# A change to a kernel

A Trainium2 kernel in raw Bass for eight cores. Each change is traced through the code before it is run; then its result is given, and at the end why.

## The inputs

The reference program's inputs, by name, type and shape, before any split over the cores:

~~~text
L0_attn_hidden_states: float32 [8, 2048, 2048]
L0_attn_slope_rate: float32 [16, 1, 1]
L0_attn_w_qkv: float32 [6144, 2048]
L0_attn_w_gate: float32 [2048, 2048]
L0_attn_w_out: float32 [2048, 2048]
L0_attn_norm_w: float32 [2048]
L0_ffn_pweight: float32 [2048, 2048, 4]
L0_ffn_nweight: float32 [2048, 2048, 4]
L0_ffn_exps: float32 [4]
L0_ffn_bexps: float32 [4]
L0_ffn_mask_weight: float32 [4]
L0_ffn_scale: float32 [1]
L0_ffn_pbias: float32 [2048, 4]
L0_ffn_nbias: float32 [2048, 4]
L0_ffn_biasscale: float32 [1]
~~~

## The kernel

This version passes the check below.

~~~python
import contextlib
import numpy as np
import concourse.bass as bass
import concourse.mybir as mybir
from concourse.bass_utils import run_bass_kernel_spmd
F32 = mybir.dt.float32
BF16 = mybir.dt.bfloat16
I32 = mybir.dt.int32
AF = mybir.ActivationFunctionType
ALU = mybir.AluOpType
NCORES = 8
T = 2048
D = 2048
NH = 16
HD = 128
NTT = T // 128
NFC = D // 128
NTG = T // 512
NBITS = 4
NW = 5
NX = 5
NHEADG = NH * 16
NG = NFC * NTG
_CO = {}
_off = 0
for _name, _w in [("id", 128), ("rampq", 128), ("idx", 128), ("tri", 128), ("rampk", 1),
                  ("slope", NH), ("pb2", NH * NBITS), ("nb2", NH * NBITS), ("exps", NBITS),
                  ("mw", NBITS), ("bexps", NBITS), ("scale", 1), ("bscale", 1)]:
    _CO[_name] = (_off, _off + _w)
    _off += _w
CW = _off
def make_groups():
    groups = []
    for tg in range(NTG):
        groups += [("v", 0, 4 * tg + i) for i in range(4)]
        groups += [(kind, 0, tg) for kind in ("k", "q", "gate")]
    for h in range(1, NH):
        groups += [("k", h, tg) for tg in range(NTG)]
        if h % 4 == 0:
            groups += [("v", h, tt) for tt in range(NTT)]
        groups += [(kind, h, tg) for kind in ("q", "gate") for tg in range(NTG)]
    groups += [("F", 0, tg) for tg in range(NTG)]
    for fc in range(NFC):
        if fc + 1 < NFC:
            groups += [("F", fc + 1, tg) for tg in range(NTG)]
        groups += [("O", fc, tg) for tg in range(NTG)]
    return groups
GROUPS = make_groups()
INDEX = {g: G for G, g in enumerate(GROUPS)}
def make_slabs():
    slabs = []
    for kind, h, i in GROUPS:
        if i == 0:
            if kind != "v":
                slabs.append((kind, h, 0, INDEX[kind, h, NTG - 1]))
            elif h > 0:
                slabs += [("v", h, part, INDEX["v", h, NTT - 1]) for part in range(4)]
    return slabs
SLABS = make_slabs()
SLAB_OF = {slab[:3]: w for w, slab in enumerate(SLABS)}
BASE = [0 if h == 0 else INDEX["k", h, 0] for h in range(NH)]
def is_ffn(w):
    return SLABS[w][0] == "F"
def nth_in_slot(w):
    return sum(1 for v in range(w % NW, w + 1, NW) if is_ffn(v) == is_ffn(w))
def make_order():
    order = {G: [] for G in range(len(GROUPS))}
    for tt in range(2, NTT):
        order[INDEX["v", 0, tt] - 2].append(("x", tt, 0))
    place = []
    for h in range(NH):
        if h == 0:
            at = dict(k=(13, 27), kv=(15, 16, 28, 29), sc=(16, 17, 25, 29), o=(23, 24, 30, 31),
                      ss=(25, 26, 32, 33))
        elif h % 4 == 0:
            at = dict(k=(2, 4), kv=(10, 14, 18, 22), sc=(23, 24, 25, 26), o=(25, 26, 27, 28),
                      ss=(27, 28, 29, 30))
        else:
            at = dict(k=(2, 4), kv=(5, 6, 7, 8), sc=(7, 8, 9, 10), o=(9, 10, 11, 12),
                      ss=(11, 12, 13, 14))
        for rank, kind in enumerate(("k", "kv", "o", "sc", "ss")):
            for c, s in enumerate(at[kind]):
                place.append((BASE[h] + s, rank, h, c, kind))
    for G, _, h, c, kind in sorted(place):
        order[G].append((kind, h, c))
    pieces = []
    for h in range(1, NH):
        if h == 1:
            starts = (1, 4)
        elif h % 4 == 0:
            starts = (-4, -1, 2, 5, 8, 11, 14, 17)
        elif h in (2, 6, 9, 11, 14):
            starts = (-4, -1, 2, 5)
        else:
            starts = (-4, -1, 2)
        pieces += [BASE[h] + s for s in starts]
    for u, G in enumerate(pieces):
        order[G].append(("wt", u, 0))
        order[G + 1].append(("wt", u, 1))
        order[G + 2].append(("wc", u, 0))
        order[G + 3].append(("wc", u, 1))
    for g in range(NTG):
        order[NHEADG + 6].append(("rb", g, 0))
    return order, pieces
def build_program():
    nc = bass.Bass("TRN2", target_bir_lowering=False)
    def din(name, shape):
        return nc.dram_tensor(name, list(shape), F32, kind="ExternalInput").ap()
    x_ap = din("x", (T, D))
    xT_ap = din("xT", (D, T))
    wproj_ap = din("wproj", (NH, 3, 128, NFC * 128))
    wv_ap = din("wv", (NH // 4, 4, 128, NFC * 128))
    wout_ap = din("wout", (NFC, 128, NH * 128))
    pn_ap = din("pn", (NFC, 4, 128, 4096))
    consts_ap = din("consts", (128, CW))
    normw_ap = din("normw", (128, NH))
    outT_ap = nc.dram_tensor("outT", [D, T], F32, kind="ExternalOutput").ap()
    wffn_dram = nc.dram_tensor("wffn_scr", [NFC, 128, NFC * 128], BF16, kind="Internal").ap()
    es = contextlib.ExitStack()
    def sb(stack, name, shape, dtype):
        return stack.enter_context(nc.sbuf_tensor(name, list(shape), dtype))
    def ps(name):
        return es.enter_context(nc.psum_tensor(name, [128, 512], F32))
    pP = [ps(f"pP{i}") for i in range(3)]
    pKV = ps("pKV")
    pSC = ps("pSC")
    pO = ps("pO")
    pSS = ps("pSS")
    pX = [pO[:].bitcast(BF16), pSS[:].bitcast(BF16)]
    pRB = [pKV, pSC, pO, pKV]
    id_bf = sb(es, "id_bf", (128, 128), BF16)
    ones_w = sb(es, "ones_w", (128, 224), BF16)
    biasW = sb(es, "biasW", (128, NFC), F32)
    normw = sb(es, "normw_sb", (128, NH), F32)
    kdec = sb(es, "kdec", (128, NH), F32)
    bd = sb(es, "bd", (128, NH), F32)
    cpos = sb(es, "cpos", (128, NBITS), F32)
    xnT = sb(es, "xnT", (128, NFC * T), BF16)
    wsl = [sb(es, f"wsl{i}", (128, NFC * 128), BF16) for i in range(NW)]
    csb = sb(es, "csb", (128, CW), F32)
    nslope = sb(es, "nslope", (128, NH), F32)
    krel = sb(es, "krel", (128, NH), F32)
    sgm = sb(es, "sgm", (128, NBITS), F32)
    btmp = sb(es, "btmp", (128, NH * NBITS), F32)
    bcnt = sb(es, "bcnt", (128, NFC), F32)
    bacc = sb(es, "bacc", (128, NFC), F32)
    babs = sb(es, "babs", (128, NFC), F32)
    bsgn = sb(es, "bsgn", (128, NFC), F32)
    mv = sb(es, "mv", (128, NTT * 2), F32)
    y_c = sb(es, "y_c", (128, NTT), F32)
    r_c = sb(es, "r_c", (128, NTT), F32)
    t_c = sb(es, "t_c", (128, NTT), F32)
    esA = contextlib.ExitStack()
    sb(esA, "heads0to3", (128, 4 * T), BF16)
    xtile = [sb(esA, f"xtile{i}", (128, D), F32) for i in range(NX)]
    xntok = [sb(esA, f"xntok{i}", (128, D), BF16) for i in range(2)]
    esA.close()
    O_sb = sb(es, "O_sb", (128, NH * T), BF16)
    esH = contextlib.ExitStack()
    pnr = [sb(esH, f"pnr{i}", (128, 4096), BF16) for i in range(2)]
    wv0 = [pnr[i // 2][:, (i % 2) * 2048:(i % 2 + 1) * 2048] for i in range(4)]
    wst = [sb(esH, f"wst{i}", (128, 512), BF16) for i in range(2)]
    wacc = sb(esH, "wacc", (128, 512), F32)
    bns = wacc[:, 0:NTT * 24]
    k_td = sb(esH, "k_td", (128, T), BF16)
    k_dim = sb(esH, "k_dim", (128, T), BF16)
    q_dim = sb(esH, "q_dim", (128, T), BF16)
    gate = sb(esH, "gate", (128, T), BF16)
    kv_bf = sb(esH, "kv_bf", (128, T), BF16)
    qdec_all = sb(esH, "qdec_all", (128, NH * 128), BF16)
    mask_all = sb(esH, "mask_all", (128, NH * 128), BF16)
    sT = [sb(esH, f"sT{i}", (128, 512), BF16) for i in range(2)]
    kv_f = sb(esH, "kv_f", (128, 512), F32)
    sq = [sb(esH, f"sq{i}", (128, 512), BF16) for i in range(2)]
    esH.close()
    esD = contextlib.ExitStack()
    xT_fc = [sb(esD, f"xT_fc{i}", (128, T), F32) for i in range(2)]
    g_t = [sb(esD, f"g_t{i}", (128, 512), BF16) for i in range(2 * NTG)]
    sel_f = sb(esD, "sel_f", (128, 512), F32)
    rv = sb(esD, "rv", (128, 512), F32)
    ry = sb(esD, "ry", (128, 512), F32)
    rt = sb(esD, "rt", (128, 512), F32)
    rsq_rep = sb(esD, "rsq_rep", (128, T), F32)
    s1 = [sb(esD, f"s1_{i}", (128, 512), F32) for i in range(2)]
    outb = [sb(esD, f"outb{i}", (128, 512), F32) for i in range(4)]
    esD.close()
    def cc(name):
        a, b = _CO[name]
        return csb[:, a:b]
    semstack = contextlib.ExitStack()
    def sem(name):
        return semstack.enter_context(nc.semaphore(name))
    d_cst = sem("d_cst")
    d_nw = sem("d_nw")
    d_v0 = sem("d_v0")
    d_x = [sem(f"d_x{i}") for i in range(NX)]
    d_w = [sem(f"d_w{i}") for i in range(NW)]
    d_wf = [sem(f"d_wf{i}") for i in range(NW)]
    d_pn = [sem(f"d_pn{i}") for i in range(2)]
    d_kt = [sem(f"d_kt{i}") for i in range(2)]
    d_wst = [sem(f"d_wst{i}") for i in range(2)]
    d_xT = [sem(f"d_xT{i}") for i in range(2)]
    d_out = [sem(f"d_out{i}") for i in range(4)]
    pe_x = sem("pe_x")
    pe_proj = sem("pe_proj")
    pe_kv = sem("pe_kv")
    pe_sc = sem("pe_sc")
    pe_o = sem("pe_o")
    pe_ss = sem("pe_ss")
    pe_rb = sem("pe_rb")
    v_own = sem("v_own")
    v_id = sem("v_id")
    v_ramp = sem("v_ramp")
    v_clip = sem("v_clip")
    v_bias = sem("v_bias")
    v_mv = sem("v_mv")
    v_xn = sem("v_xn")
    v_tr = sem("v_tr")
    v_kv = sem("v_kv")
    v_kvb = sem("v_kvb")
    v_sT = sem("v_sT")
    v_q = sem("v_q")
    v_gate = sem("v_gate")
    v_og = sem("v_og")
    v_w = sem("v_w")
    v_ry = sem("v_ry")
    v_rsq = sem("v_rsq")
    v_mulr = sem("v_mulr")
    v_mulg = sem("v_mulg")
    v_fin = sem("v_fin")
    g_own = sem("g_own")
    g_rstd = sem("g_rstd")
    a_dec = sem("a_dec")
    a_sgm = sem("a_sgm")
    a_bias = sem("a_bias")
    a_xev = sem("a_xev")
    a_proj = sem("a_proj")
    a_sq = sem("a_sq")
    a_pn = sem("a_pn")
    a_rb = sem("a_rb")
    a_rt = sem("a_rt")
    order, pieces = make_order()
    def ones_at(g):
        return ones_w[:, 96 - 32 * g:224 - 32 * g]
    def wait_bank(e, G):
        kind, a, b = GROUPS[G]
        if kind == "gate":
            e.wait_ge(v_gate, 4 * a + b + 1)
        elif kind == "F":
            e.wait_ge(a_proj, NHEADG + 4 * a + b + 1)
        elif kind == "O":
            e.wait_ge(v_mulr, 4 * a + b + 1)
        else:
            e.wait_ge(a_proj, G + 1)
    def wait_slab(e, w):
        if is_ffn(w):
            e.wait_ge(d_wf[w % NW], 16 * nth_in_slot(w))
        else:
            e.wait_ge(d_w[w % NW], 16 * nth_in_slot(w))
    def tensor_program(e):
        def x_transposes(tt):
            e.wait_ge(v_xn, tt + 1)
            if tt > 0:
                e.wait_ge(a_xev, 2 * tt)
            for half in range(2):
                for s in range(8):
                    fc = half * 8 + s
                    i = e.transpose(pX[half][:, s * 128:(s + 1) * 128],
                                    xntok[tt % 2][:, fc * 128:(fc + 1) * 128], id_bf[:])
                i.then_inc(pe_x, 1)
        def attention(kind, h, c):
            vt = h * T
            if kind == "kv":
                e.wait_ge(v_tr, 2 * h + 1 + c // 2)
                if 4 * h + c > 0:
                    e.wait_ge(v_kv, 4 * h + c)
                for i in range(4):
                    j = 4 * c + i
                    r = e.matmul(pKV[:, i * 128:(i + 1) * 128], k_td[:, j * 128:(j + 1) * 128],
                                 O_sb[:, vt + j * 128:vt + (j + 1) * 128], start=True, stop=True)
                r.then_inc(pe_kv, 1)
            elif kind == "sc":
                if 4 * h + c > 0:
                    e.wait_ge(v_sT, 4 * h + c)
                for i in range(4):
                    j = 4 * c + i
                    r = e.matmul(pSC[:, i * 128:(i + 1) * 128], k_dim[:, j * 128:(j + 1) * 128],
                                 q_dim[:, j * 128:(j + 1) * 128], start=True, stop=True)
                r.then_inc(pe_sc, 1)
            elif kind == "o":
                e.wait_ge(v_q, 4 * h + c + 1)
                if h == 0 and c == 0:
                    e.wait_ge(a_xev, 2 * NTT)
                if h == 0 and c >= 2:
                    e.wait_ge(v_kvb, c + 1)
                if 4 * h + c > 0:
                    e.wait_ge(v_og, 4 * h + c)
                for i in range(4):
                    j = 4 * c + i
                    if j > 0:
                        e.matmul(pO[:, i * 128:(i + 1) * 128], kv_bf[:, (j - 1) * 128:j * 128],
                                 q_dim[:, j * 128:(j + 1) * 128], start=True, stop=False)
                    r = e.matmul(pO[:, i * 128:(i + 1) * 128],
                                 O_sb[:, vt + j * 128:vt + (j + 1) * 128],
                                 sT[c % 2][:, i * 128:(i + 1) * 128], start=(j == 0), stop=True)
                r.then_inc(pe_o, 1)
            else:
                e.wait_ge(a_sq, 4 * h + c + 1)
                e.matmul(pSS[:], ones_at(c), sq[c % 2][:], start=(h == 0 and c == 0),
                         stop=(h == NH - 1 and c == 3)).then_inc(pe_ss, 1)
        e.wait_ge(v_id, 1)
        x_transposes(0)
        x_transposes(1)
        for G, (kind, a, b) in enumerate(GROUPS):
            if kind == "v":
                if a == 0:
                    e.wait_ge(a_xev, 2 * (b + 1))
                    if b == 0:
                        e.wait_ge(d_v0, 64)
                    slabs = wv0
                else:
                    w = SLAB_OF["v", a, 0]
                    if b == 0:
                        for part in range(4):
                            wait_slab(e, w + part)
                    slabs = [wsl[(w + part) % NW] for part in range(4)]
            else:
                w = SLAB_OF[kind, a, 0]
                rhs = O_sb if kind == "O" else xnT
                if kind == "O" and a == 0 and b == 0:
                    e.wait_ge(v_og, 4 * NH)
                if b == 0:
                    wait_slab(e, w)
            if G >= 3:
                wait_bank(e, G - 3)
            for c in range(NFC):
                if kind == "v":
                    i = e.matmul(pP[G % 3][:], xnT[:, c * T + b * 128:c * T + (b + 1) * 128],
                                 slabs[c // 4][:, (c % 4) * 512:(c % 4 + 1) * 512],
                                 start=(c == 0), stop=(c == NFC - 1))
                else:
                    i = e.matmul(pP[G % 3][:], wsl[w % NW][:, c * 128:(c + 1) * 128],
                                 rhs[:, c * T + b * 512:c * T + (b + 1) * 512],
                                 start=(c == 0), stop=(c == NFC - 1))
            i.then_inc(pe_proj, 1)
            for kind, a, b in order[G]:
                if kind == "x":
                    x_transposes(a)
                elif kind in ("kv", "sc", "o", "ss"):
                    attention(kind, a, b)
                elif kind == "rb":
                    if a == 0:
                        e.wait_ge(v_rsq, 1)
                    if a == 3:
                        e.wait_ge(a_rb, 1)
                    e.matmul(pRB[a][:], sel_f[:, a * 128:(a + 1) * 128], rv[:],
                             start=True, stop=True).then_inc(pe_rb, 1)
    def vector_program(e):
        own = [0]
        def mark(i):
            own[0] += 1
            i.then_inc(v_own, 1)
        def settle():
            e.wait_ge(v_own, own[0])
        def token_stats(tt):
            e.wait_ge(d_x[tt % NX], 16 * (tt // NX + 1))
            for p in range(4):
                i = e.bn_stats(out=bns[:, tt * 24 + 6 * p:tt * 24 + 6 * p + 6],
                               in_=xtile[tt % NX][:, p * 512:(p + 1) * 512])
            mark(i)
            settle()
            e.bn_aggr(out=mv[:, 2 * tt:2 * tt + 2],
                      in_=bns[:, tt * 24:tt * 24 + 24]).then_inc(v_mv, 1)
        def token_norm(tt):
            e.wait_ge(g_rstd, tt + 1)
            if tt >= 2:
                e.wait_ge(pe_x, 2 * (tt - 1))
            e.tensor_scalar(out=xntok[tt % 2][:], in0=xtile[tt % NX][:],
                            scalar1=mv[:, 2 * tt:2 * tt + 1], scalar2=r_c[:, tt:tt + 1],
                            op0=ALU.subtract, op1=ALU.mult).then_inc(v_xn, 1)
        def attention(kind, h, c):
            n = 4 * h + c
            if kind == "k":
                e.wait_ge(d_kt[c], 16 * (h + 1))
                half = k_td[:, c * 1024:(c + 1) * 1024]
                e.tensor_scalar_mul(out=half, in0=half,
                                    scalar1=kdec[:, h:h + 1]).then_inc(v_tr, 1)
            elif kind == "kv":
                e.wait_ge(pe_kv, n + 1)
                if n > 0:
                    e.wait_ge(v_kvb, n)
                last = 3 if c < 3 else 2
                for i in range(last + 1):
                    if c == 0 and i == 0:
                        r = e.tensor_copy(out=kv_f[:, 0:128], in_=pKV[:, 0:128])
                    else:
                        p = (i + 3) % 4
                        if i > 0:
                            settle()
                        r = e.scalar_tensor_tensor(out=kv_f[:, i * 128:(i + 1) * 128],
                                                   in0=kv_f[:, p * 128:(p + 1) * 128],
                                                   scalar=bd[:, h:h + 1],
                                                   in1=pKV[:, i * 128:(i + 1) * 128],
                                                   op0=ALU.mult, op1=ALU.add)
                    if i < last:
                        mark(r)
                r.then_inc(v_kv, 1)
                e.wait_ge(v_kv, n + 1)
                w = (last + 1) * 128
                e.tensor_copy(out=kv_bf[:, c * 512:c * 512 + w], in_=kv_f[:, 0:w]).then_inc(v_kvb, 1)
            elif kind == "sc":
                e.wait_ge(pe_sc, n + 1)
                e.tensor_tensor(out=sT[c % 2][:].rearrange("p (j m) -> p j m", m=128),
                                in0=pSC[:].rearrange("p (j m) -> p j m", m=128),
                                in1=mask_all[:, h * 128:(h + 1) * 128].unsqueeze(1).broadcast_to(
                                    [128, 4, 128]), op=ALU.mult).then_inc(v_sT, 1)
                qv = q_dim[:, c * 512:(c + 1) * 512].rearrange("p (j m) -> p j m", m=128)
                e.tensor_tensor(out=qv, in0=qv,
                                in1=qdec_all[:, h * 128:(h + 1) * 128].unsqueeze(1).broadcast_to(
                                    [128, 4, 128]), op=ALU.mult).then_inc(v_q, 1)
            elif kind == "o":
                e.wait_ge(a_sq, n + 1)
                e.wait_ge(v_gate, n + 1)
                e.scalar_tensor_tensor(out=O_sb[:, h * T + c * 512:h * T + (c + 1) * 512], in0=pO[:],
                                       scalar=normw[:, h:h + 1], in1=gate[:, c * 512:(c + 1) * 512],
                                       op0=ALU.mult, op1=ALU.mult).then_inc(v_og, 1)
        def weight_piece(u, part):
            b = u % 2
            if part == 0:
                e.wait_ge(a_pn, 2 * u + 2)
                mark(e.tensor_sub(out=pnr[b][:, 0:2048], in0=pnr[b][:, 0:2048],
                                  in1=pnr[b][:, 2048:4096]))
                settle()
                mark(e.tensor_scalar_mul(out=wacc[:], in0=pnr[b][:, 0:512], scalar1=cpos[:, 0:1]))
                settle()
                mark(e.scalar_tensor_tensor(out=wacc[:], in0=pnr[b][:, 512:1024], scalar=cpos[:, 1:2],
                                            in1=wacc[:], op0=ALU.mult, op1=ALU.add))
                return
            settle()
            mark(e.scalar_tensor_tensor(out=wacc[:], in0=pnr[b][:, 1024:1536], scalar=cpos[:, 2:3],
                                        in1=wacc[:], op0=ALU.mult, op1=ALU.add))
            settle()
            if u >= 2:
                e.wait_ge(d_wst[b], 16 * (u // 2))
            e.scalar_tensor_tensor(out=wst[b][:], in0=pnr[b][:, 1536:2048], scalar=cpos[:, 3:4],
                                   in1=wacc[:], op0=ALU.mult, op1=ALU.add).then_inc(v_w, 1)
        def bias_counts():
            e.wait_ge(a_bias, 2)
            mark(e.tensor_single_scalar(out=bcnt[:], in_=babs[:], scalar=0.5, op=ALU.is_ge))
            for k in range(1, 15):
                settle()
                mark(e.scalar_tensor_tensor(out=bcnt[:], in0=babs[:], scalar=k + 0.5, in1=bcnt[:],
                                            op0=ALU.is_ge, op1=ALU.add))
            settle()
            mark(e.tensor_mul(out=bcnt[:], in0=bcnt[:], in1=bsgn[:]))
            settle()
            e.tensor_scalar(out=biasW[:], in0=bcnt[:], scalar1=1.0 / 15.0, scalar2=cc("bscale"),
                            op0=ALU.mult, op1=ALU.mult).then_inc(v_bias, 1)
        def piece_factors():
            e.wait_ge(a_sgm, 1)
            mark(e.tensor_scalar(out=sgm[:], in0=sgm[:], scalar1=0.5, scalar2=0.5,
                                 op0=ALU.mult, op1=ALU.add))
            settle()
            mark(e.tensor_mul(out=cpos[:], in0=sgm[:], in1=cc("exps")))
            settle()
            mark(e.tensor_scalar(out=cpos[:], in0=cpos[:], scalar1=cc("scale"), scalar2=0.5,
                                 op0=ALU.mult, op1=ALU.mult))
        def cut_masks(h0, h1):
            e.wait_ge(a_dec, 1)
            mv3 = mask_all[:, h0 * 128:h1 * 128].rearrange("p (h m) -> p h m", m=128)
            mark(e.tensor_tensor(out=mv3, in0=mv3, in1=cc("tri").unsqueeze(1).broadcast_to(
                [128, h1 - h0, 128]), op=ALU.mult))
        e.wait_ge(d_cst, 16)
        e.tensor_scalar_mul(out=krel[:], in0=cc("slope"), scalar1=cc("rampk"))
        e.tensor_scalar_mul(out=nslope[:], in0=cc("slope"), scalar1=-1.0).then_inc(v_ramp, 1)
        e.tensor_copy(out=id_bf[:], in_=cc("id")).then_inc(v_id, 1)
        mark(e.memset(ones_w[:], 0.0))
        settle()
        e.memset(ones_w[:, 96:128], 1.0)
        mark(e.tensor_sub(out=btmp[:], in0=cc("pb2"), in1=cc("nb2")))
        btr = btmp[:].rearrange("p (g n) -> p n g", n=NBITS)
        bx = cc("bexps")
        settle()
        mark(e.tensor_scalar_mul(out=bacc[:], in0=btr[:, 0, :], scalar1=bx[:, 0:1]))
        for n in range(1, NBITS):
            settle()
            mark(e.scalar_tensor_tensor(out=bacc[:], in0=btr[:, n, :], scalar=bx[:, n:n + 1],
                                        in1=bacc[:], op0=ALU.mult, op1=ALU.add))
        settle()
        e.tensor_scalar(out=bacc[:], in0=bacc[:], scalar1=1.0, scalar2=-1.0,
                        op0=ALU.min, op1=ALU.max).then_inc(v_clip, 1)
        token_stats(0)
        for tt in range(4):
            token_stats(tt + 1)
            token_norm(tt)
        for G, (group, ga, gb) in enumerate(GROUPS):
            for kind, tt, _ in order[G]:
                if kind == "x":
                    if tt + 3 < NTT:
                        token_stats(tt + 3)
                    if tt + 2 < NTT:
                        token_norm(tt + 2)
            if G == 14:
                cut_masks(0, 1)
            if G == 22:
                e.wait_ge(d_nw, 16)
            if G == 27:
                cut_masks(1, NH)
                piece_factors()
            if G == BASE[4] + 6:
                bias_counts()
            if group == "O":
                fc, tg = ga, gb
                gi = 4 * fc + tg
                par, ob = gi % 2, gi % 4
                e.wait_ge(pe_proj, G + 1)
                if fc == 0:
                    e.wait_ge(a_rb, tg + 1)
                e.tensor_tensor(out=s1[par][:], in0=pP[G % 3][:],
                                in1=rsq_rep[:, tg * 512:(tg + 1) * 512],
                                op=ALU.mult).then_inc(v_mulr, 1)
                e.wait_ge(v_mulr, gi + 1)
                e.wait_ge(a_proj, NHEADG + gi + 1)
                e.tensor_tensor(out=s1[par][:], in0=s1[par][:], in1=g_t[gi % 8][:],
                                op=ALU.mult).then_inc(v_mulg, 1)
                e.wait_ge(v_mulg, gi + 1)
                if tg == 0:
                    e.wait_ge(d_xT[fc % 2], 16 * (fc // 2 + 1))
                if gi >= 4:
                    e.wait_ge(d_out[ob], 16 * (gi // 4))
                e.tensor_tensor(out=outb[ob][:], in0=s1[par][:],
                                in1=xT_fc[fc % 2][:, tg * 512:(tg + 1) * 512],
                                op=ALU.add).then_inc(v_fin, 1)
            for kind, a, b in order[G]:
                if kind in ("k", "kv", "sc", "o"):
                    attention(kind, a, b)
                elif kind == "ss" and a == NH - 1 and b == 3:
                    e.wait_ge(pe_ss, 4 * NH)
                    e.wait_ge(pe_o, 4 * NH)
                    mark(e.memset(sel_f[:], 0.0))
                    settle()
                    for g in range(NTG):
                        e.memset(sel_f[32 * g:32 * g + 1, g * 128:(g + 1) * 128], 1.0)
                    e.tensor_scalar(out=ry[:], in0=pSS[:], scalar1=1.0 / D, scalar2=1e-6,
                                    op0=ALU.mult, op1=ALU.add).then_inc(v_ry, 1)
                    e.wait_ge(a_rt, 1)
                    mark(e.reciprocal(out=rv[:], in_=rt[:]))
                    settle()
                    mark(e.tensor_mul(out=rt[:], in0=rv[:], in1=rv[:]))
                    settle()
                    mark(e.tensor_mul(out=rt[:], in0=rt[:], in1=ry[:]))
                    settle()
                    mark(e.tensor_scalar(out=rt[:], in0=rt[:], scalar1=-0.5, scalar2=1.5,
                                         op0=ALU.mult, op1=ALU.add))
                    settle()
                    e.tensor_mul(out=rv[:], in0=rv[:], in1=rt[:]).then_inc(v_rsq, 1)
            if group == "gate":
                tg = gb
                e.wait_ge(a_proj, G + 1)
                e.tensor_scalar(out=gate[:, tg * 512:(tg + 1) * 512], in0=pP[G % 3][:], scalar1=0.5,
                                scalar2=0.5, op0=ALU.mult, op1=ALU.add).then_inc(v_gate, 1)
            for kind, a, b in order[G]:
                if kind == "wc":
                    weight_piece(a, b)
    def scalar_program(e):
        def x_evict(tt):
            xv = xnT[:].rearrange("p (c t) -> p c t", t=T)
            for half in range(2):
                e.wait_ge(pe_x, 2 * tt + half + 1)
                e.copy(out=xv[:, half * 8:(half + 1) * 8, tt * 128:(tt + 1) * 128],
                       in_=pX[half].rearrange("p (s t) -> p s t", t=128)).then_inc(a_xev, 1)
        e.wait_ge(v_ramp, 1)
        for h in range(NH):
            e.activation(out=qdec_all[:, h * 128:(h + 1) * 128], in_=cc("rampq"), func=AF.Exp,
                         scale=nslope[:, h:h + 1])
            e.activation(out=mask_all[:, h * 128:(h + 1) * 128], in_=cc("idx"), func=AF.Exp,
                         scale=nslope[:, h:h + 1])
        e.activation(out=kdec[:], in_=krel[:], func=AF.Exp, scale=-1.0)
        e.activation(out=bd[:], in_=cc("slope"), func=AF.Exp, scale=-128.0).then_inc(a_dec, 1)
        e.wait_ge(v_clip, 1)
        e.activation(out=babs[:], in_=bacc[:], func=AF.Abs, scale=15.0).then_inc(a_bias, 1)
        e.activation(out=bsgn[:], in_=bacc[:], func=AF.Sign).then_inc(a_bias, 1)
        x_evict(0)
        x_evict(1)
        for G, (group, ga, gb) in enumerate(GROUPS):
            if group in ("k", "q"):
                e.wait_ge(pe_proj, G + 1)
                dst = k_dim if group == "k" else q_dim
                e.activation(out=dst[:, gb * 512:(gb + 1) * 512], in_=pP[G % 3][:],
                             func=AF.Silu).then_inc(a_proj, 1)
                if group == "k" and gb % 2 == 1:
                    half = gb // 2
                    if ga > 0:
                        e.wait_ge(pe_kv, 4 * (ga - 1) + 2 * half + 2)
                    e.wait_ge(a_proj, G + 1)
                    e.dma_start_transpose(
                        out=k_td[:, half * 1024:(half + 1) * 1024].rearrange("p (j d) -> p j d", d=128),
                        in_=k_dim[:, half * 1024:(half + 1) * 1024]).then_inc(d_kt[half], 16)
            elif group == "v":
                e.wait_ge(pe_proj, G + 1)
                dst = O_sb[:, ga * T:(ga + 4) * T].rearrange("p (h t) -> p h t", t=T)
                e.activation(out=dst[:, :, gb * 128:(gb + 1) * 128],
                             in_=pP[G % 3][:].rearrange("p (h d) -> p h d", d=128),
                             func=AF.Silu).then_inc(a_proj, 1)
            elif group == "gate":
                e.wait_ge(pe_proj, G + 1)
                e.activation(out=pP[G % 3][:], in_=pP[G % 3][:], func=AF.Tanh,
                             scale=0.5).then_inc(a_proj, 1)
            elif group == "F":
                gi = 4 * ga + gb
                e.wait_ge(pe_proj, G + 1)
                if gi == 0:
                    e.wait_ge(v_bias, 1)
                    e.wait_ge(v_w, 64)
                    e.wait_ge(d_wst[0], 16 * 32)
                    e.wait_ge(d_wst[1], 16 * 32)
                if ga > 1:
                    e.wait_ge(v_mulg, gi - 7)
                e.activation(out=g_t[gi % 8][:], in_=pP[G % 3][:], func=AF.Silu,
                             bias=biasW[:, ga:ga + 1]).then_inc(a_proj, 1)
            if G == 26:
                e.activation(out=sgm[:], in_=cc("mw"), func=AF.Tanh, scale=0.5).then_inc(a_sgm, 1)
            for kind, a, b in order[G]:
                if kind == "x":
                    x_evict(a)
                elif kind == "o":
                    n = 4 * a + b
                    e.wait_ge(pe_o, n + 1)
                    if n >= 2:
                        e.wait_ge(pe_ss, n - 1)
                    e.activation(out=sq[b % 2][:], in_=pO[:], func=AF.Square).then_inc(a_sq, 1)
                elif kind == "ss" and a == NH - 1 and b == 3:
                    e.wait_ge(v_ry, 1)
                    e.activation(out=rt[:], in_=ry[:], func=AF.Sqrt).then_inc(a_rt, 1)
                elif kind == "wt":
                    if b == 0:
                        e.wait_ge(d_pn[a % 2], 16 * (a // 2 + 1))
                    half = pnr[a % 2][:, b * 2048:(b + 1) * 2048]
                    e.activation(out=half, in_=half, func=AF.Tanh, scale=0.5).then_inc(a_pn, 1)
                elif kind == "rb":
                    e.wait_ge(pe_rb, a + 1)
                    e.copy(out=rsq_rep[:, a * 512:(a + 1) * 512], in_=pRB[a][:]).then_inc(a_rb, 1)
    def sync_program(e):
        def spill(u):
            e.wait_ge(v_w, u + 1)
            e.dma_start(out=wffn_dram[u // 4, :, (u % 4) * 512:(u % 4) * 512 + 512],
                        in_=wst[u % 2][:]).then_inc(d_wst[u % 2], 16)
        def load_ffn(fc):
            w = SLAB_OF["F", fc, 0]
            e.wait_ge(pe_proj, SLABS[w - NW][3] + 1)
            e.wait_ge(d_wst[1], 16 * min(32, 2 * fc + 2))
            e.wait_ge(d_wst[0], 16 * min(32, 2 * fc + 2))
            e.dma_start(out=wsl[w % NW][:], in_=wffn_dram[fc]).then_inc(d_wf[w % NW], 16)
        def load_xT(fc):
            e.dma_start(out=xT_fc[fc % 2][:],
                        in_=xT_ap[fc * 128:(fc + 1) * 128, :]).then_inc(d_xT[fc % 2], 16)
        e.dma_start(out=csb[:], in_=consts_ap).then_inc(d_cst, 16)
        for tt in range(NTT):
            if tt >= NX:
                e.wait_ge(v_xn, tt - NX + 1)
            e.dma_start(out=xtile[tt % NX][:],
                        in_=x_ap[tt * 128:(tt + 1) * 128, :]).then_inc(d_x[tt % NX], 16)
            if tt == 3:
                e.dma_start(out=normw[:], in_=normw_ap).then_inc(d_nw, 16)
        for u in range(61):
            spill(u)
        load_ffn(0)
        spill(61)
        load_ffn(1)
        spill(62)
        spill(63)
        load_xT(0)
        load_xT(1)
        load_ffn(2)
        for fc in range(NFC):
            for tg in range(NTG):
                gi = 4 * fc + tg
                e.wait_ge(v_fin, gi + 1)
                e.dma_start(out=outT_ap[fc * 128:(fc + 1) * 128, tg * 512:(tg + 1) * 512],
                            in_=outb[gi % 4][:]).then_inc(d_out[gi % 4], 16)
            if fc + 2 < NFC:
                load_xT(fc + 2)
            if fc + 3 < NFC:
                load_ffn(fc + 3)
        for i in range(4):
            e.wait_ge(d_out[i], 16 * (NG // 4))
    def gpsimd_program(e):
        def load_slab(w):
            kind, a, part, _ = SLABS[w]
            if kind == "v":
                src = wv_ap[a // 4, part]
            elif kind == "O":
                src = wout_ap[a]
            else:
                src = wproj_ap[a, ("k", "q", "gate").index(kind)]
            e.dma_start(out=wsl[w % NW][:], in_=src).then_inc(d_w[w % NW], 16)
        def load_piece(u):
            e.dma_start(out=pnr[u % 2][:], in_=pn_ap[u // 4, u % 4]).then_inc(d_pn[u % 2], 16)
        own = [0]
        def mark(i):
            own[0] += 1
            i.then_inc(g_own, 1)
        def settle():
            e.wait_ge(g_own, own[0])
        def token_rstd(tt):
            c = slice(tt, tt + 1)
            e.wait_ge(v_mv, tt + 1)
            mark(e.tensor_scalar(out=y_c[:, c], in0=mv[:, 2 * tt + 1:2 * tt + 2], scalar1=1e-5,
                                 scalar2=None, op0=ALU.add))
            settle()
            mark(e.tensor_scalar(out=r_c[:, c].bitcast(I32), in0=y_c[:, c].bitcast(I32), scalar1=-0.5,
                                 scalar2=1597463007.0, op0=ALU.mult, op1=ALU.add))
            for k in range(3):
                settle()
                mark(e.tensor_mul(out=t_c[:, c], in0=r_c[:, c], in1=r_c[:, c]))
                settle()
                mark(e.tensor_mul(out=t_c[:, c], in0=t_c[:, c], in1=y_c[:, c]))
                settle()
                mark(e.tensor_scalar(out=t_c[:, c], in0=t_c[:, c], scalar1=-0.5, scalar2=1.5,
                                     op0=ALU.mult, op1=ALU.add))
                settle()
                i = e.tensor_mul(out=r_c[:, c], in0=r_c[:, c], in1=t_c[:, c])
                if k < 2:
                    mark(i)
            i.then_inc(g_rstd, 1)
        for part in range(4):
            e.dma_start(out=wv0[part], in_=wv_ap[0, part]).then_inc(d_v0, 16)
        for tt in range(NTT):
            token_rstd(tt)
            if tt < NW:
                load_slab(tt)
        for G in range(len(GROUPS)):
            for w in range(NW, len(SLABS)):
                if SLABS[w - NW][3] == G and not is_ffn(w):
                    e.wait_ge(pe_proj, G + 1)
                    load_slab(w)
            if G == INDEX["v", 0, NTT - 1]:
                e.wait_ge(pe_proj, G + 1)
                load_piece(0)
                load_piece(1)
            for kind, u, part in order[G]:
                if kind == "wc" and part == 1 and u + 2 < 64:
                    e.wait_ge(v_w, u + 1)
                    load_piece(u + 2)
    with nc.Block() as block:
        @block.tensor
        def _(e):
            tensor_program(e)
        @block.vector
        def _(e):
            vector_program(e)
        @block.scalar
        def _(e):
            scalar_program(e)
        @block.sync
        def _(e):
            sync_program(e)
        @block.gpsimd
        def _(e):
            gpsimd_program(e)
    semstack.close()
    es.close()
    return nc
def host_inputs(inputs):
    def arr(name):
        return np.asarray(inputs[name], dtype=np.float32)
    x = arr("L0_attn_hidden_states")
    slope = arr("L0_attn_slope_rate").reshape(NH)
    w_qkv = arr("L0_attn_w_qkv").reshape(NH, 3, HD, NFC, 128)
    w_gate = arr("L0_attn_w_gate").reshape(NH, 1, HD, NFC, 128)
    w_out = arr("L0_attn_w_out")
    norm_w = arr("L0_attn_norm_w")
    pweight = arr("L0_ffn_pweight")
    nweight = arr("L0_ffn_nweight")
    C = np.ascontiguousarray
    consts = np.zeros((128, CW), dtype=np.float32)
    def setc(name, val):
        a, b = _CO[name]
        consts[:, a:b] = val
    p = np.arange(128, dtype=np.float32).reshape(128, 1)
    m = np.arange(128, dtype=np.float32).reshape(1, 128)
    setc("id", np.eye(128, dtype=np.float32))
    setc("rampq", m + 1.0)
    setc("idx", np.maximum(m - p, 0.0))
    setc("tri", (m >= p).astype(np.float32))
    setc("rampk", 127.0 - p)
    setc("slope", slope.reshape(1, NH))
    setc("pb2", arr("L0_ffn_pbias").reshape(NH, 128, NBITS).transpose(1, 0, 2).reshape(128, NH * NBITS))
    setc("nb2", arr("L0_ffn_nbias").reshape(NH, 128, NBITS).transpose(1, 0, 2).reshape(128, NH * NBITS))
    setc("exps", arr("L0_ffn_exps").reshape(1, NBITS))
    setc("mw", arr("L0_ffn_mask_weight").reshape(1, NBITS))
    setc("bexps", arr("L0_ffn_bexps").reshape(1, NBITS))
    setc("scale", arr("L0_ffn_scale").reshape(1, 1))
    setc("bscale", arr("L0_ffn_biasscale").reshape(1, 1))
    w4 = np.concatenate([w_qkv[:, 1:2], w_qkv[:, 0:1], w_gate], axis=1)
    wproj = C(w4.transpose(0, 1, 4, 3, 2)).reshape(NH, 3, 128, NFC * 128)
    wv = w_qkv[:, 2].reshape(4, 4, HD, 4, 4, 128)
    wv = C(wv.transpose(0, 3, 5, 4, 1, 2)).reshape(4, 4, 128, NFC * 128)
    wout = C(w_out.reshape(NFC, 128, NH, 128).transpose(0, 3, 2, 1)).reshape(NFC, 128, NH * 128)
    pn = np.stack([pweight, nweight]).reshape(2, NFC, 128, 4, 4, 128, NBITS)
    pn = C(pn.transpose(1, 3, 5, 0, 6, 4, 2)).reshape(NFC, 4, 128, 4096)
    shared = {
        "wproj": wproj,
        "wv": wv,
        "wout": wout,
        "pn": pn,
        "consts": consts,
        "normw": C(norm_w.reshape(NH, 128).T),
    }
    in_maps = []
    for c in range(NCORES):
        im = dict(shared)
        im["x"] = C(x[c])
        im["xT"] = C(x[c].T)
        in_maps.append(im)
    return in_maps
def kernel(**inputs):
    in_maps = host_inputs(inputs)
    nc = build_program()
    res = run_bass_kernel_spmd(nc, in_maps, core_ids=list(range(NCORES)))
    out = np.stack([np.ascontiguousarray(r["outT"].T) for r in res.results])
    return out
~~~

## The check

Each version is built for the chip and then run in the instruction-level simulator with its race detector on. The run must end, and the outputs must be finite and agree with the reference within bounds. A version can fail by a data race, a semaphore race, a deadlock, NaN or inf, wrong values, a read of memory that it has not written, or a refusal by the build. The simulator fills memory that was never written with NaN and refuses most reads of bytes that still belong to an earlier tile.

## Change 1, to the kernel above

~~~diff
--- before.py
+++ after.py
@@ -70,14 +70,14 @@
     place = []
     for h in range(NH):
         if h == 0:
-            at = dict(k=(13, 27), kv=(15, 16, 28, 29), sc=(16, 17, 25, 29), o=(23, 24, 30, 31),
-                      ss=(25, 26, 32, 33))
+            at = dict(k=(16, 29), kv=(18, 19, 30, 31), sc=(19, 20, 25, 29), o=(23, 24, 32, 33),
+                      ss=(25, 26, 34, 35))
         elif h % 4 == 0:
-            at = dict(k=(2, 4), kv=(10, 14, 18, 22), sc=(23, 24, 25, 26), o=(25, 26, 27, 28),
+            at = dict(k=(5, 7), kv=(10, 14, 18, 22), sc=(23, 24, 25, 26), o=(25, 26, 27, 28),
                       ss=(27, 28, 29, 30))
         else:
-            at = dict(k=(2, 4), kv=(5, 6, 7, 8), sc=(7, 8, 9, 10), o=(9, 10, 11, 12),
-                      ss=(11, 12, 13, 14))
+            at = dict(k=(5, 7), kv=(7, 8, 9, 10), sc=(9, 10, 11, 12), o=(11, 12, 13, 14),
+                      ss=(13, 14, 15, 16))
         for rank, kind in enumerate(("k", "kv", "o", "sc", "ss")):
             for c, s in enumerate(at[kind]):
                 place.append((BASE[h] + s, rank, h, c, kind))
@@ -86,13 +86,13 @@
     pieces = []
     for h in range(1, NH):
         if h == 1:
-            starts = (1, 4)
+            starts = (2, 5)
         elif h % 4 == 0:
-            starts = (-4, -1, 2, 5, 8, 11, 14, 17)
+            starts = (-2, 1, 4, 7, 10, 13, 16, 19)
         elif h in (2, 6, 9, 11, 14):
-            starts = (-4, -1, 2, 5)
+            starts = (-3, 0, 3, 5)
         else:
-            starts = (-4, -1, 2)
+            starts = (-2, 1, 4)
         pieces += [BASE[h] + s for s in starts]
     for u, G in enumerate(pieces):
         order[G].append(("wt", u, 0))
~~~

### Trace

1. The hunks, in order.
 - Head 0: `k` 13,27→16,29; `kv` 15,16,28,29→18,19,30,31; `sc` 16,17,25,29→19,20,25,29; `o` 2,3 30,31→32,33; `ss` 2,3 32,33→34,35. Touches k_td, k_dim, q_dim, kv_f, kv_bf, sT, sq, pKV, pSC, pO, pSS and their semaphores.
 - Heads 4, 8, 12: `k` 2,4→5,7 (k_td, v_tr).
 - Other heads: `k` 5,7, `kv` 7–10, `sc` 9–12, `o` 11–14, `ss` 13–16.
 - Pieces: the four `starts` tuples move (pnr, wacc, wst, v_w, d_pn, d_wst).

2. Group numbers. Head 0 has 28 groups: k at 4, 11, 18, 25; q at 5, 12, 19, 26; gate at 6, 13, 20, 27. Head 1 has BASE 28: k 28–31, q 32–35, gate 36–39. BASE[2]=40 and BASE[15]=244. Head 4 runs 64–91.

3. Does head 0's moved `k` still find its data? The half-0 transpose is issued by the scalar program after G=11, half 1 after G=25. The vector `k` waits `e.wait_ge(d_kt[c], 16 * (h + 1))`. `kv` 0 at 18 waits v_tr ≥ 1; `kv` 2 at 30 waits v_tr ≥ 2, raised at 29. The counts fit.

4. Are kv_bf values ready for `o`? In head 0, c=0,1 rely on v_q: vector order at 19 is `kv` 1 (rank 1), then `sc` 0, so v_q=1 follows both copies on that queue. For c=2,3 the wait is v_kvb ≥ 3, 4, met by `kv` at 30 and 31. In a normal head, `kv` 2 at offset 9 precedes `sc` 0 at 9, and `kv` 3 at 10 precedes `sc` 3 at 12. Closed.

5. Is q_dim overwritten before the later `o`? Head 0's `o` 2 is at 32 and `o` 3 at 33; head 1's q chunks 2 and 3 are evicted at 34 and 35 after `e.wait_ge(pe_proj, G + 1)`. The Trainium skill on the tensor engine states that matmuls complete in program order, so pe_proj=35 follows `o` 2. In a normal head `o` 3 is at 14 and the next q chunk 0 at 16. Closed.

6. Is k_td overwritten early? Head 1's transposes wait pe_kv ≥ 2 (G=29) and ≥ 4 (G=31). The fourth `kv` is in order[31], after group 31. The scalar program raises a_proj for 31 before that wait, and the tensor queue needs only v_kv ≥ 3, from vector 30. No cycle.

7. Is k_dim overwritten while something still reads it? It has two readers, `sc` and the asynchronous transpose. For `sc`: c=2 is at 25 and c=3 at 29, and the overwrites are at 30 and 31. Closed for that reader.

8. The transpose reader. At G=25 the scalar queue issues `in_=k_dim[:, half * 1024:(half + 1) * 1024]` with half=1, reading columns 1024–2047, completion on d_kt[1]. At G=30 the scalar engine writes `dst[:, gb * 512:(gb + 1) * 512]` with gb=2, columns 1024–1535 of k_dim. Its only wait is pe_proj ≥ 31. Which path carries d_kt[1]=16 to that write? The only waiter on d_kt[1] is the vector `k` 1, which raises v_tr to 2; the only waiter on v_tr is the tensor `kv`.

9. In the old table `kv` 2 stood at 28, ahead of group 30, so pe_proj=31 implied the DMA had ended. In the new table `kv` 2 is in order[30], which runs after group 30's `i.then_inc(pe_proj, 1)`. So pe_proj=31 can be reached without v_tr=2.

10. Could another wait cover it? Group 30 waits bank 27, v_gate ≥ 4, raised by the vector program at G=27, before `k` 1 at 29. `sc` 3 at 29 waits v_sT ≥ 3, raised by vector `sc` 2 at 25. Groups 28 and 29 wait a_proj only. The scalar program at 26–30 waits pe_proj, and pe_kv ≥ 2 at 29. At 30 its `wt` comes after the eviction. Issuing a DMA from the scalar queue is not its completion: the Trainium skill on DMA says the completion semaphore is the ordering a kernel author has. Nothing orders the transpose's read before the write.

11. The neighbouring chunks. Head 1's chunks 0 and 1 (G=28, 29) touch half 0, covered by `kv` 0 at 18. Chunk 3 at 31 is covered because `kv` 2 at 30 precedes group 31. In a normal head, `kv` 2 at offset 9 precedes the next head's chunk 2 at 14. In head 4, `kv` 2 is at 18 and the overwrite at 30. The gap is the single write at G=30.

12. sT, sq and pSS. At offset 11 `o` 0 (rank 2) precedes `sc` 2, so pe_sc implies the sT[0] read is over. For head 1, `sc` 0 at 37 follows head 0's `o` 2 at 32. `ss` stays two groups behind `o`, and `e.wait_ge(pe_ss, n - 1)` still follows its producer. The last x transposes are at 22, before `o` at 23 and `ss` at 25. Closed.

13. Pieces. The count is 2 + 3·8 + 5·4 + 6·3 = 64. The closest starts are 3 and 5: `wc` of the first at 5, 6 and of the next at 7, 8, so wacc is not interleaved. The first piece at 30 reaches `wc` at 32, after `piece_factors` at 27. The last starts at 248 and ends at 251, before F at 256, whose waits on v_w 64 and d_wst remain. Sync's spill order stands: `load_ffn(0)` and `load_ffn(1)` wait on slabs ending by group 243. No deadlock appears.

14. The tail. `ss` 3 of head 15 lands at 260, `rb` at 262 and the first O group at 264, so v_rsq is raised before it is needed. sel_f, rv, ry and rt lie over k_dim and q_dim, last read at 258. g_t lies over wst, wacc and k_td, last used at 254. Closed.

15. Weighing. One fault is found: the eviction at G=30 writes k_dim[1024:1536] with no ordering against head 0's half-1 transpose read. The DMA has about five groups to finish, so values would probably be right; a detector that goes by ordering is still expected to report it on any schedule. The forecast is a data race.

Verdict before the run: it fails with a data race (chance of passing: 8 in 100).

### Result

The version failed with a data race.

~~~text
RaceCondition: Single-core race (core 0)
WRITE(k_dim) without proper synchronization with prior op READ(k_dim) that updates d_kt1 to 16, but this WRITE only waited on d_kt1 >= 0. The prior op is SDMA packets on HWDGE queue of Activation (qActDynamicHW) engines 0,1,2,3,4,5,6,7,8,9,10,11,12,13,14,15 (#1 on engine 0).
Prior Instruction I-11313 : ACT DmaTransposeAnt out=[dt.bfloat16@k_td_set+1024:[[2048, 128], [128, 8], [1, 128]]] in=[dt.bfloat16@k_dim_set+1024:[[2048, 128], [1, 1024]]] tile_src_rows=16 tile_src_cols=128  update:S[d_kt1]+=16
Current Instruction I-11327 : ACT Activation out=[dt.bfloat16@k_dim_set+1024:[[2048, 128], [1, 512]]] in=[dt.float32@pP0_set:[[512, 128], [1, 512]], 0, 1, 0] func=ActivationFunctionType.Silu  update:S[a_proj]++1
~~~

## Trying a fix

Steps 8 to 10 found this fault. I-11313 is head 0's half-1 transpose from G=25, completing on d_kt1 at 16; I-11327 is the Silu eviction of group 30 into k_dim[1024:1536]. Head 0's `kv` 2 at slot 30 sits too late; slot 29 puts its v_tr wait before group 30.

~~~diff
--- before.py
+++ after.py
@@ -71,5 +71,5 @@
     for h in range(NH):
         if h == 0:
-            at = dict(k=(16, 29), kv=(18, 19, 30, 31), sc=(19, 20, 25, 29), o=(23, 24, 32, 33),
+            at = dict(k=(16, 29), kv=(18, 19, 29, 31), sc=(19, 20, 25, 29), o=(23, 24, 32, 33),
                       ss=(25, 26, 34, 35))
         elif h % 4 == 0:
~~~

The chain becomes d_kt[1] at 16, vector `k` 1, v_tr at 2, tensor `kv` 2, then pe_proj at 31 before the eviction. In slot 29 rank puts `k` before `kv`, and v_kv ≥ 2 was met at 19, so no cycle appears. kv_bf is still written before `o` 2, and no count or space changes. A second fault hidden behind the first in the moved tables is the remaining risk, judged small. Chance of passing: 93 in 100.

The patched version passed the check.

The pass confirms the chain through `kv` 2 in slot 29, and that nothing the first fault hid fails this check; the patched version was not run on a chip. It cures the fault. It gives up the one group that the change had left between `k` 1 and `kv` 2, so group 30's matmuls now wait for v_tr ≥ 2. A v_tr wait in the scalar program before that eviction is another place, not run.

## Why change 1 failed

The deciding rule, from the Trainium skill on DMA, is that a DMA's full completion count, not its issue, orders it with a compute engine's later work.

Before the change at least two paths protected the write. `kv` 2 stood at 28, ahead of group 30 on the tensor queue. `k` 1 stood at 27, ahead of that group's v_gate increment on the vector queue, and group 30 waits v_gate ≥ 4. The change took both away.

On a chip the read is equally unordered, so a late transpose would take head 1's values. That is likely rare with some five groups between; not run.

The trace in hindsight. The forecast was right, by the real cause. Steps 8 to 10 decided it.

Step 10 has one false phrase: "Groups 28 and 29 wait a_proj only". Group 28 has b == 0, so it also runs `wait_slab`, d_w[3] ≥ 16 for slab 3. That count comes from the Pool prologue load and carries no d_kt, so the finding stands. The step also leaves out the scalar program's own a_proj ≥ 30 at G=29, which carries no d_kt either, and it does not name the v_gate path that `k` 1 at 27 had given. In step 12, for c=2 and 3 of heads 1 to 15, the `ss` that `e.wait_ge(pe_ss, n - 1)` needs stands after `o` in the same group, not before it; that `ss` waits only on an earlier a_sq, so no cycle arises.

The first run settles that the detector reports this pair; the pass of the patched version agrees with the trace's finding of a single gap. Whether values would also have gone wrong is not run.

To carry over. When attention steps are moved relative to the projection groups, check each asynchronous DMA that reads a reused buffer: where the next writer is a compute engine and relies on the wait chain from the DMA's completion semaphore, that chain must still reach it before that write, because issue from the same queue does not order them.
